# A change to a kernel

A Trainium2 kernel in Tile for eight cores. Each change is traced through the code before it is run; then its result is given, and at the end why.

## The inputs

From the reference program:

~~~python
kernel_name = 'mk_adj_preln_d1_adj_r2_a637f5'
_drawn_inputs = setup_float32
def setup_float32(seed: int=0):
    np.random.seed(seed)
    _w = jnp.asarray
    def _rec_inputs():
        import jax
        import jax.numpy as jnp
        _gk = jax.random.key(0)
        x = -0.0005207 + 1.001 * jax.random.normal(jax.random.fold_in(_gk, 1), (4096, 256), jnp.float32)
        _a = jax.random.bernoulli(jax.random.fold_in(_gk, 2), 0.00390625, (4096, 4096))
        _af = _a.astype(jnp.float32)
        adj = _af
        return (x, adj)
    x, adj = _rec_inputs()
    def _L0_gnn_setup():
        import jax, jax.numpy as jnp
        import numpy as np
        N = 2048
        INPUT_DIM = 256
        KEY_DIM = 64
        OUT_DIM = 256
        N_HEADS = 8
        IDENTITY_BIAS = 0.01
        MASK_VAL = 1e+16
        def _xavier(key, shape, gain=np.sqrt(2.0)):
            std = gain * np.sqrt(2.0 / (shape[-2] + shape[-1]))
            return jax.random.normal(key, shape, dtype=jnp.float32) * np.float32(std)
        key = jax.random.key(0)
        kx, ka, kk, kq, kv, ko = jax.random.split(key, 6)
        node_matrix = jax.random.normal(kx, (N, INPUT_DIM), dtype=jnp.float32)
        adjacency_matrix = jax.random.bernoulli(ka, 0.01, (N, N)).astype(jnp.float32)
        Wks = _xavier(kk, (N_HEADS, INPUT_DIM, KEY_DIM))
        Wqs = _xavier(kq, (N_HEADS, INPUT_DIM, KEY_DIM))
        Wvs = _xavier(kv, (N_HEADS, INPUT_DIM, KEY_DIM))
        Wo = _xavier(ko, (N_HEADS, KEY_DIM, OUT_DIM))
        return {'node_matrix': node_matrix, 'adjacency_matrix': adjacency_matrix, 'Wks': Wks, 'Wqs': Wqs, 'Wvs': Wvs, 'Wo': Wo}
    _L0_gnn_all = _L0_gnn_setup()
    _L0_gnn_in = {k: v for k, v in _L0_gnn_all.items() if k in ('Wks', 'Wqs', 'Wvs', 'Wo')}
    del _L0_gnn_all
    return {'x': x, 'adj': adj, 'L0_gnn_Wks': _L0_gnn_in['Wks'], 'L0_gnn_Wqs': _L0_gnn_in['Wqs'], 'L0_gnn_Wvs': _L0_gnn_in['Wvs'], 'L0_gnn_Wo': _L0_gnn_in['Wo']}
def setup_float32(seed=0):
    import zlib
    import numpy as np
    out = dict(_drawn_inputs(seed))
    spreads = {}
    factors = {}
    for name, (base, spread) in spreads.items():
        noise = np.random.default_rng([zlib.crc32(name.encode()), seed]).standard_normal(out[name].shape)
        drawn = base * np.exp(spread * noise) if base else spread * noise
        out[name] = jnp.asarray(drawn.astype(out[name].dtype))
    for name, factor in factors.items():
        out[name] = (out[name] * factor).astype(out[name].dtype)
    return out
def setup_inputs():
    return {k: jnp.asarray(v).astype(jnp.bfloat16) for k, v in setup_float32(0).items()}
~~~

## The kernel

This version passes the check below.

~~~python
from contextlib import ExitStack
import concourse.bass as bass
import concourse.tile as tile
from concourse import mybir
from concourse.masks import make_identity
BF = mybir.dt.bfloat16
F32 = mybir.dt.float32
ACTF = mybir.ActivationFunctionType
ALU = mybir.AluOpType
AX = mybir.AxisListType
H, D, KD, NQ, NK = 8, 256, 64, 512, 4096
NS = 8
VW = 129
EXP001 = 1.0100501670841680
PBUFS = 11
def input_shard_spec():
    rows = (("core_a", "core_b", "hbm"), None)
    return {"x": rows, "adj": rows}
def kernel(tc, ins, outs):
    with ExitStack() as ctx:
        body(tc, ins, outs, ctx)
def body(tc, ins, outs, ctx):
    nc = tc.nc
    x, adj = ins["x"], ins["adj"]
    wk, wq, wv, wo = (ins["L0_gnn_" + n] for n in ("Wks", "Wqs", "Wvs", "Wo"))
    out = outs[0]
    groups = [list(range(8))]
    const = ctx.enter_context(tc.tile_pool(name="const", bufs=1))
    work = ctx.enter_context(tc.tile_pool(name="work", bufs=2))
    stage = ctx.enter_context(tc.tile_pool(name="stage", bufs=6))
    ppool = ctx.enter_context(tc.tile_pool(name="p", bufs=PBUFS))
    start = ExitStack()
    opsum = start.enter_context(tc.tile_pool(name="start", bufs=8, space=bass.MemoryType.PSUM))
    ctx.enter_context(tc.manual_schedule())
    def after(a, b, reason):
        tc.add_manual_dep(a.ins, b.ins.name,
                          mybir.DependencyInfo(mybir.DependencyClass.Sync, mybir.DependencyReason.DATA),
                          reason=reason)
    x_sb = const.tile([128, 4, D], BF, name="x_sb")
    for t in range(4):
        nc.sync.dma_start(out=x_sb[:, t], in_=x[t * 128:(t + 1) * 128, :])
    wk_sb = const.tile([128, H, 2, KD], BF, name="wk_sb")
    wq_sb = const.tile([128, H, 2, KD], BF, name="wq_sb")
    wv_sb = const.tile([128, H, 2, KD], BF, name="wv_sb")
    rest = []
    def load_w(h0, h1):
        for w_sb, w in ((wk_sb, wk), (wv_sb, wv), (wq_sb, wq)):
            rest.append(nc.sync.dma_start(out=w_sb[:, h0:h1].rearrange("p h c k -> p h (c k)"),
                              in_=w[h0:h1].rearrange("h (p c) k -> p h (c k)", c=2)))
    load_w(0, 2)
    adjn, adj_dma = [], []
    def load_adj(b):
        a = stage.tile([128, 4, NQ], BF, name=f"adjn{b}", tag="stage")
        adj_dma.append(nc.sync.dma_start(
            out=a[:], in_=adj[:, b * NQ:(b + 1) * NQ].rearrange("(t p) c -> p t c", p=128)))
        adjn.append(a)
    for b in range(3):
        load_adj(b)
    epst = const.tile([128, 1], F32, name="epst")
    nc.vector.memset(epst[:], 1e-5)
    warm = const.tile([128, 1], F32, name="warm")
    nc.scalar.activation(out=warm[:], in_=epst[:], func=ACTF.Sqrt)
    spin = const.tile([128, NQ], BF, name="spin")
    nc.vector.memset(spin[:], 0.0)
    sp = opsum.tile([128, NQ], F32, name="sp", tag="o")
    def spins(n):
        for _ in range(n):
            nc.tensor.matmul(sp[:], lhsT=spin[:, 0:128], rhs=spin[:], start=True, stop=True)
    spins(10)
    ident = const.tile([128, 128], BF, name="ident")
    make_identity(nc, ident[:])
    onehot = const.tile([128, 16], F32, name="onehot")
    nc.gpsimd.memset(onehot[:], 0.0)
    nc.gpsimd.memset(onehot[:, 7:8], 1.0)
    mine = const.tile([128, NS], F32, name="mine")
    pid = nc.gpsimd.partition_id()
    nc.gpsimd.tensor_copy(out=mine[:], in_=onehot[:, bass.ds(7 - pid, NS)])
    dtab = const.tile([128, NS, 128], BF, name="dtab")
    for s in range(NS):
        nc.gpsimd.tensor_scalar(out=dtab[:, s], in0=ident[:], scalar1=mine[:, s:s + 1], scalar2=EXP001,
                                op0=ALU.mult, op1=ALU.mult)
    k_loc = [const.tile([128, 512], BF, name=f"kl{g}") for g in range(4)]
    v_loc = [const.tile([128, 4, VW], BF, name=f"vl{g}") for g in range(4)]
    k_all = [const.tile([128, NS, 512], BF, name=f"ka{g}") for g in range(1, 4)]
    k_head = [const.tile([128, NS, 256], BF, name=f"kh{h}") for h in range(2)]
    v_all = [const.tile([128, NS, 4 * VW], BF, name=f"va{g}") for g in range(4)]
    for g in range(4):
        nc.gpsimd.memset(v_loc[g][:, :, 64:65], 1.0)
    stats = const.tile([128, 4, 6], F32, name="stats")
    mv = const.tile([128, 4, 2], F32, name="mv")
    rstd = const.tile([128, 4], F32, name="rstd")
    h_sb = const.tile([128, 4, D], BF, name="h_sb")
    for t in range(4):
        nc.vector.bn_stats(out=stats[:, t], in_=x_sb[:, t])
    for t in range(4):
        nc.vector.bn_aggr(out=mv[:, t], in_=stats[:, t])
    nc.scalar.activation(out=rstd[:], in_=mv[:, :, 1], func=ACTF.Sqrt, bias=epst[:])
    nc.scalar.activation(out=warm[:], in_=epst[:], func=ACTF.Exp)
    nc.vector.reciprocal(out=rstd[:], in_=rstd[:])
    hT = const.tile([128, 2, NQ], BF, name="hT")
    tp = [opsum.tile([128, NQ], BF, name=f"tp{c}", tag="o") for c in range(2)]
    for t in range(4):
        nc.vector.tensor_scalar(out=h_sb[:, t], in0=x_sb[:, t], scalar1=mv[:, t, 0:1], scalar2=rstd[:, t:t + 1],
                                op0=ALU.subtract, op1=ALU.mult)
        hv = h_sb[:, t].rearrange("p (d c) -> p c d", c=2)
        for c in range(2):
            nc.tensor.transpose(tp[c][:, t * 128:(t + 1) * 128], hv[:, c], ident[:])
    nc.vector.tensor_scalar_max(out=hT[:, 0], in0=tp[0][:], scalar1=0.0)
    nc.scalar.activation(out=hT[:, 1], in_=tp[1][:], func=ACTF.Relu)
    qT = const.tile([128, H, NQ], BF, name="qT")
    def copy(eng, out, in_):
        return nc.scalar.copy(out=out, in_=in_) if eng is nc.scalar else eng.tensor_copy(out=out, in_=in_)
    def k_pair(g, eng):
        ps = opsum.tile([128, 2, 256], F32, name="kps", tag="o")
        for hh in range(2):
            for c in range(2):
                for par in range(2):
                    rhs = hT[:, c].rearrange("p (j r i) -> p r j i", j=2, r=2)[:, par]
                    nc.tensor.matmul(ps[par * 64:(par + 1) * 64, hh], lhsT=wk_sb[:, 2 * g + hh, c], rhs=rhs,
                                     start=(c == 0), stop=(c == 1))
        copy(eng, k_loc[g][:], ps[:].rearrange("p h k -> p (h k)"))
    def k_one(h, eng):
        ps = opsum.tile([128, 256], F32, name="k1s", tag="o")
        for c in range(2):
            for par in range(2):
                rhs = hT[:, c].rearrange("p (j r i) -> p r j i", j=2, r=2)[:, par]
                nc.tensor.matmul(ps[par * 64:(par + 1) * 64], lhsT=wk_sb[:, h, c], rhs=rhs,
                                 start=(c == 0), stop=(c == 1))
        return copy(eng, k_loc[0][:, h * 256:(h + 1) * 256], ps[:])
    def v_pair(g, eng):
        ps = opsum.tile([128, 4, 2, 64], F32, name="vps", tag="o")
        for l in range(4):
            for c in range(2):
                nc.tensor.matmul(ps[:, l], lhsT=hT[:, c, l * 128:(l + 1) * 128],
                                 rhs=wv_sb[:, 2 * g:2 * g + 2, c], start=(c == 0), stop=(c == 1))
        o = v_loc[g][:]
        copy(eng, o[:, :, 0:64], ps[:, :, 0])
        return copy(eng, o[:, :, 65:129], ps[:, :, 1])
    def q_head(h, eng):
        ps = opsum.tile([128, NQ], F32, name="qps", tag="o")
        for c in range(2):
            for par in range(2):
                nc.tensor.matmul(ps[par * 64:(par + 1) * 64], lhsT=wq_sb[:, h, c], rhs=hT[:, c],
                                 start=(c == 0), stop=(c == 1))
        if eng is nc.scalar:
            return nc.scalar.mul(out=qT[:, h], in_=ps[:], mul=KD ** -0.5)
        else:
            return nc.vector.tensor_scalar_mul(out=qT[:, h], in0=ps[:], scalar1=KD ** -0.5)
    mT = const.tile([128, 32 * NQ + NQ], BF, name="mT")
    nmask = [0]
    def mask(s, half, eng=None):
        nmask[0] += 1
        ps = opsum.tile([128, 2, NQ], BF, name="mps", tag="o")
        for l in range(2):
            for t in range(4):
                k0 = (2 * half + l) * 128
                nc.tensor.transpose(ps[:, l, t * 128:(t + 1) * 128], adjn[s][:, t, k0:k0 + 128], ident[:])
        o = s * 2048 + half * 1024
        copy(eng or nc.vector, mT[:, o:o + 1024], ps[:].rearrange("p l q -> p (l q)"))
        if half and s > 0:
            diag(s)
    def diag(s):
        o = s * 2048
        dg = mT[:, o:o + 2560].rearrange("p (l q) -> p l q", l=4)[:, :, 0:128]
        nc.vector.tensor_tensor(out=dg, in0=dg, in1=dtab[:, s:s + 1].broadcast_to([128, 4, 128]), op=ALU.max)
    def send(dst, src, sem):
        n = cc.remote_dma_broadcast_einops(dst[:], src, remote_sem=cc.sems[sem], repeat="R p f -> S p R f")
        cc.wait_inc(cc.sems[sem], n, acquire=[dst[:]])
        return cc.last_trigger
    def send_k(g):
        return send(k_all[g - 1], k_loc[g][:], g)
    def send_v(g):
        return send(v_all[g], v_loc[g][:].rearrange("p l k -> p (l k)"), 4 + g)
    def send_kh(h):
        return send(k_head[h], k_loc[0][:, h * 256:(h + 1) * 256], 8 * h)
    wo_sb = const.tile([128, 4, D], BF, name="wo_sb")
    cctx = tc.collective(replica_groups=groups, shared_outs=[t[:] for t in k_head + k_all + v_all], sems=9)
    cc = cctx.__enter__()
    mask(0, 0, nc.scalar)
    k0 = k_one(0, nc.vector)
    send_kh(0)
    for b in range(3, 8):
        load_adj(b)
        after(adj_dma[b], k0, "queue behind the first exchange")
    k_one(1, nc.scalar)
    q_head(0, nc.vector)
    v_pair(0, nc.scalar)
    mask(0, 1, nc.scalar)
    mask(1, 0)
    q_head(1, nc.scalar)
    diag(0)
    start.close()
    spsum = ctx.enter_context(tc.tile_pool(name="s", bufs=2, space=bass.MemoryType.PSUM, reuse_waits="tile"))
    opsum = ctx.enter_context(tc.tile_pool(name="o", bufs=2, space=bass.MemoryType.PSUM, reuse_waits="tile"))
    def load_rest(dep):
        n = len(rest)
        load_w(2, 8)
        rest.append(nc.sync.dma_start(out=wo_sb[:], in_=wo[:, :, :].rearrange("(g h) k o -> (h k) g o", h=2)))
        for d in rest[n:]:
            after(d, dep, "queue behind the first exchange")
    HP = H - 2
    units = [(h, 0, 512, [[kt] for kt in range(a, min(a + 3, 32))]) for h in range(HP) for a in range(0, 32, 3)]
    pieces = [(0, 128), (128, 256), (256, 384), (384, 448), (448, 512)]
    for q0, q1 in pieces:
        k = 512 // (q1 - q0)
        units += [(h, q0, q1, [[2 * k * e + 2 * i + par for i in range(k)] for par in range(2)])
                  for h in (H - 2, H - 1) for e in range(16 // k)]
    onat = [const.tile([128, 4, 128], BF, name=f"onat{g}") for g in range(4)]
    on = [const.tile([128, NQ], BF, name=f"on{g}") for g in range(4)]
    acc = const.tile([128, 4, D], F32, name="acc")
    fin = const.tile([128, 4, D], BF, name="fin")
    o_ps, s_of, p_of = {}, {}, {}
    def kt_of(h, r, s, j):
        if h < 2:
            return k_head[h][r, s, j * 128:j * 128 + 128]
        c0 = (h % 2) * 256 + j * 128
        return k_all[h // 2 - 1][r, s, c0:c0 + 128]
    def qk(n):
        h, q0, q1, bk = units[n]
        w = q1 - q0
        ps = spsum.tile([128, 1536], F32, name="sps", tag="s")
        for i in range(len(bk[0])):
            for k, kts in enumerate(bk):
                s, l = divmod(kts[i], 4)
                par, j = l % 2, l // 2
                r = slice(par * 64, par * 64 + 64)
                nc.tensor.matmul(ps[:, k * 512 + i * w:k * 512 + (i + 1) * w], lhsT=kt_of(h, r, s, j),
                                 rhs=qT[r, h, q0:q1], start=True, stop=True)
        s_of[n] = ps
    def ex(n):
        m = len(units[n][3]) * 512
        p = ppool.tile([128, 1536], BF, name="pt", tag="p")
        e = nc.scalar.activation(out=p[:, :m], in_=s_of.pop(n)[:, :m], func=ACTF.Exp)
        p_of[n] = p
        return e
    def mul(n, eng):
        h, q0, q1, bk = units[n]
        p = p_of[n]
        if q1 - q0 == NQ:
            a, m = bk[0][0], len(bk) * 512
            eng.tensor_tensor(out=p[:, :m], in0=p[:, :m], in1=mT[:, a * NQ:a * NQ + m], op=ALU.mult)
            return
        k = len(bk[0])
        mk = mT[:, :32 * NQ].rearrange("p (e i r q) -> p e r i q", i=k, r=2, q=NQ)[:, bk[0][0] // (2 * k), :, :, q0:q1]
        pf = p[:, :1024].rearrange("p (r i q) -> p r i q", r=2, i=k)
        eng.tensor_tensor(out=pf, in0=pf, in1=mk, op=ALU.mult)
    def pv(n):
        h, q0, q1, bk = units[n]
        g, w = h // 2, q1 - q0
        qw, po, n_t = min(w, 128), q0 % 128, max(w // 128, 1)
        first, last = bk[0][0] == 0, bk[-1][-1] == 31
        if first:
            o_ps[h, q0] = opsum.tile([128, NQ], F32, name="ops", tag="o")
        o = o_ps[h, q0]
        p = p_of.pop(n)
        mms = [(k, i, kt, t) for k, kts in enumerate(bk) for i, kt in enumerate(kts) for t in range(n_t)]
        for k, i, kt, t in mms:
            s, l = divmod(kt, 4)
            c0, c = l * VW + (h % 2) * 64, k * 512 + i * w + t * qw
            nc.tensor.matmul(o[po:po + qw, t * 65:t * 65 + 65], lhsT=p[:, c:c + qw], rhs=v_all[g][:, s, c0:c0 + 65],
                             start=first and (k, i, kt, t) == mms[0], stop=last and (k, i, kt, t) == mms[-1])
        if last:
            norm(h, q0, q1)
        return last
    def tiles(q0, q1):
        po, t0 = q0 % 128, q0 // 128
        return slice(po, po + min(q1 - q0, 128)), slice(t0, t0 + max((q1 - q0) // 128, 1))
    def norm(h, q0, q1):
        pr, ts = tiles(q0, q1)
        n = ts.stop - ts.start
        o = o_ps[h, q0][pr, :n * 65].rearrange("p (t k) -> p t k", k=65)
        sc, vc = (64, 0) if h % 2 == 0 else (0, 1)
        rc = work.tile([128, 4], F32, name="rc")
        nc.vector.reciprocal(out=rc[pr, :n], in_=o[:, :, sc])
        nc.vector.tensor_tensor(out=onat[h // 2][pr, ts, (h % 2) * 64:(h % 2) * 64 + 64], in0=o[:, :, vc:vc + 64],
                                in1=rc[pr, :n].unsqueeze(2).broadcast_to([pr.stop - pr.start, n, 64]), op=ALU.mult)
    def flip(h, q0, q1):
        g = h // 2
        pr, ts = tiles(q0, q1)
        ps = o_ps[h, q0][:].bitcast(BF)
        c = 0
        for t in range(ts.start, ts.stop):
            w = pr.stop - pr.start
            nc.tensor.transpose(ps[:, c:c + w], onat[g][pr, t], ident[pr, pr])
            c += w
        nc.vector.tensor_copy(out=on[g][:, q0:q1], in_=ps[:, :c])
    def proj(g0, g1, q0, q1, key, base, dst):
        pr, ts = tiles(q0, q1)
        n, w = ts.stop - ts.start, pr.stop - pr.start
        ps = o_ps[key][:].rearrange("p (t d) -> p t d", d=D)[pr, 2 - n:]
        for t in range(n):
            for g in range(g0, g1):
                nc.tensor.matmul(ps[:, t], lhsT=on[g][:, q0 + t * w:q0 + t * w + w], rhs=wo_sb[:, g],
                                 start=(g == g0), stop=(g == g1 - 1))
        nc.vector.tensor_add(out=dst[pr, ts], in0=ps, in1=base[pr, ts])
    every = [stage.tile([128, NS, D], BF, name=f"every{i}", tag="stage") for i in range(4)]
    ov = out[:, :].rearrange("(r t p) d -> p r t d", r=8, p=128)
    def send_rows(i):
        q0, q1 = pieces[i]
        pr, ts = tiles(q0, q1)
        e = every[ts.start][pr]
        n = cc.remote_dma_broadcast_einops(e, fin[pr, ts.start], remote_sem=cc.sems[i], repeat="R p f -> S p R f")
        cc.wait_inc(cc.sems[i], n, acquire=[e])
        nc.sync.dma_start(out=ov[pr, :, ts.start], in_=e)
    todo = [(t, True, mask, 1 + i // 2, i % 2) for i, t in enumerate((0, 0, 1, 1, 2, 2, 3, 4, 4, 5, 6, 7, 7), 1)]
    todo += [(2, False, send_v, 0), (2, False, send_kh, 1)]
    for i, g in ((13, 1), (24, 2), (44, 3)):
        todo += [(i, True, k_pair, g, nc.vector), (i + 1, True, v_pair, g, nc.vector),
                 (i + 1, False, send_k, g), (i + 1, False, send_v, g)]
    todo += [(i, True, q_head, h, nc.vector) for i, h in ((18, 2), (27, 3), (33, 4), (37, 5), (49, 6), (56, 7))]
    todo.sort(key=lambda e: e[0])
    live = set()
    done = {}
    def at(i, f, *a):
        done.setdefault(i, []).append((f, a))
    def extras(i):
        for f, a in done.get(i, []):
            f(*a)
    N = len(units)
    tail0 = 11 * HP
    im = ip = 0
    for i in range(N + 12):
        if i == tail0:
            cctx.__exit__(None, None, None)
            cctx = tc.collective(replica_groups=groups, shared_outs=[e[:] for e in every], sems=len(pieces))
            cc = cctx.__enter__()
        if i == 0:
            qk(0)
        if i + 1 < N:
            qk(i + 1)
        if i < N:
            e = ex(i)
            if i == 3:
                load_rest(e)
        if i < tail0:
            extras(i)
        bank = 0
        while todo and todo[0][0] <= i:
            if todo[0][1]:
                if bank == 2 or len(live) > 1:
                    break
                bank += 1
            e = todo.pop(0)
            e[2](*e[3:])
        if i < tail0:
            mlag = 1 if i < 14 else 0
            plag = min(9, max(3, 9 - (i - 10) // 3))
        else:
            mlag, plag = 0, 2 if i < N else 0
        while im <= min(i - mlag, N - 1) and units[im][3][-1][-1] < 4 * (nmask[0] // 2):
            mul(im, nc.gpsimd if (im % 5 in (1, 3) if im < 20 else im % 7 == 2 and im < N - 18) else nc.vector)
            im += 1
        while ip <= min(i - plag, im - 1):
            h, q0, q1, _ = units[ip]
            if h not in live:
                live.add(h)
            if pv(ip):
                if h == 7:
                    at(i + 1, flip, h, q0, q1)
                    at(i + 2, proj, 3, 4, q0, q1, (h, q0), acc, fin)
                    at(i + 2, send_rows, pieces.index((q0, q1)))
                elif h == 6:
                    pass
                elif h % 2 == 1:
                    at(i + 2, flip, h, 0, 512)
                if h == 5:
                    at(i + 4, proj, 0, 3, 0, 256, (5, 0), x_sb, acc)
                    at(i + 6, proj, 0, 3, 256, 512, (5, 0), x_sb, acc)
                at(i + (0 if h % 2 == 0 else 6 if h == 5 else 2), live.discard, h)
                if h % 2 == 0:
                    live.discard(h)
            ip += 1
        if i >= tail0:
            extras(i)
    assert not todo
    cctx.__exit__(None, None, None)
~~~

## The check

Each version is built for the chip and then run in the instruction-level simulator with its race detector on. The run must end, and the outputs must be finite and agree with the reference within bounds. A version can fail by a data race, a semaphore race, a deadlock, NaN or inf, wrong values, a read of memory that it has not written, or a refusal by the build. The simulator fills memory that was never written with NaN and refuses most reads of bytes that still belong to an earlier tile. Tile gives a tile its slot at its first write; tiles of one tag take their slots in the order in which the code first writes them, while other ready work may be reordered; a deadlock over slots is found when the kernel is built.

## Change 1, to the kernel above

~~~diff
--- before.py
+++ after.py
@@ -346,7 +346,7 @@
             mlag = 1 if i < 14 else 0
             plag = min(9, max(3, 9 - (i - 10) // 3))
         else:
-            mlag, plag = 0, 2 if i < N else 0
+            mlag, plag = 0, 2 if i < N - 1 else 1 if i < N else 0
         while im <= min(i - mlag, N - 1) and units[im][3][-1][-1] < 4 * (nmask[0] // 2):
             mul(im, nc.gpsimd if (im % 5 in (1, 3) if im < 20 else im % 7 == 2 and im < N - 18) else nc.vector)
             im += 1
@@ -366,9 +366,7 @@
                 if h == 5:
                     at(i + 4, proj, 0, 3, 0, 256, (5, 0), x_sb, acc)
                     at(i + 6, proj, 0, 3, 256, 512, (5, 0), x_sb, acc)
-                at(i + (0 if h % 2 == 0 else 6 if h == 5 else 2), live.discard, h)
-                if h % 2 == 0:
-                    live.discard(h)
+                at(i + (1 if h % 2 == 0 else 7 if h == 5 else 3), live.discard, h)
             ip += 1
         if i >= tail0:
             extras(i)
~~~

### Trace

1. Hunks.
 - Hunk 1: the tail lag `plag` is 2 for i < N-1, 1 at i = N-1, and 0 from N on. It touches the step at which `pv` emits its matmuls, the PSUM tag "o" (2 slots) and the "p" tiles.
 - Hunk 2: `live.discard` runs through `at` only, at i+1 for even heads, i+7 for h = 5, i+3 for other odd heads. The immediate discard is gone. It touches the `live` set, which gates `todo`.

2. Sizes. Six heads give 11 units each, so `tail0` = 66. Pieces of 128 columns have k = 4 and 8 units over two heads; pieces of 64 have k = 8 and 4 units. N = 66 + 24 + 8 = 98. Piece 3 (384..448) is units 90,91 (h6) and 92,93 (h7). Piece 4 is 94,95 (h6) and 96,97 (h7).

3. What moves in hunk 1? At i = 97, `while ip <= min(i - plag, im - 1)` formerly ended at unit 95 and now ends at 96. At i = 98 it formerly emitted 96 and 97, now 97 alone. Is unit 96 ready? With `mlag` 0, im reaches 98 at step 97, so `mul(96)` and `ex(96)` were emitted at step 96. Its p tile is in `p_of`. Closed.

4. Does unit 96 find a slot of "o"? It is `first` for (7,448), so it opens a new tile. `pv(93)` closed (7,384) at step 95; its `flip` is at 96 and `proj` at 97. For i >= tail0, `extras(i)` follows the pv loop, so that `proj`, which writes `o_ps[key]`, is now emitted after `pv(96)`. If (7,448) had to take the slot of (7,384), PE would wait on its own later matmuls: a deadlock.

5. Which slots are held then? (7,384) holds one. (6,448) opened at step 96 and holds the other; `pv(95)` at step 97 is its last and calls `norm`, whose `tensor_tensor` is the tile's final access (h = 6 has no flip or proj). That is emitted before `pv(96)`. The slot of (6,448) can therefore be freed by instructions already ahead. Would the allocator pick it, rather than rotate? The printed schedule already needs this: h5 ends at step 67 and its second `proj` is at 73, yet (7,0) opens with unit 70 at step 72, while h5 holds one slot and (6,0), normed at 71, leaves the other. Slots come from a free pool, so (7,448) takes the slot of (6,448).

6. Is there a cross-engine cycle? PE `pv(96)` waits for VectorE `norm(6,448)`, which sits behind `mul(97)`. That needs `ex(97)`, which needs `qk(97)`, emitted on PE at step 96. All precede `pv(96)`. The later `proj` needs the flip copy from step 96. No cycle.

7. Do accumulations disturb each other? The group of unit 96 stays open while `proj(7,384)` issues with `start`. The Trainium skill's PSUM page limits the clearing by `first_mm` to one bank and its written quadrants. The two tiles occupy different banks, so unit 97 still adds to 96's sums. Engine collisions need one bank too; the banks differ.

8. The finish: `pv(97)` remains at step 98, so flip is at 99, proj and `send_rows(4)` at 100, below N + 12 = 110. `send_rows(3)` remains at 97. Collective semaphores and their counts do not move.

9. Hunk 2, even heads. Before `tail0`, `extras` precedes the todo loop. h0 ends at step 17 (plag 7). The old immediate discard was seen by the todo at 18; the new one runs in `extras(18)`, still ahead of that todo. Same effect; likewise h2 (35) and h4 (57).

10. Odd heads. h1 ends with unit 21 at step 25 (plag 4); h2 starts at 26. At step 27 `live` is {1,2}, so `len(live) > 1` now breaks the todo loop, and `q_head(3)`, due at 27, moves to 28. Is qT for h3 then late? Its first unit is 33, and `qk(33)` is emitted at step 32. Closed. `q_head(3)` finds the slot of h1, whose flip is at 27.

11. h3 ends at step 46 and h4 starts at 47, so step 48 is newly blocked. Nothing falls due there: items are at 44, 45 and 49. h5 ends at 67, after the last item (q_head(7), 56). `assert not todo` holds. In the tail a discard of an absent or re-added head is harmless, as only todo reads `live`.

12. Weighing. The delayed discards shift only `q_head(3)`, by one step with four to spare. The riskiest access is the first write of (7,448) ahead of `proj` on (7,384); it closes because `norm(h, q0, q1)` of (6,448) is already emitted and frees the other slot. The forecast is that the version passes.

Verdict before the run: it passes the check (chance of passing: 88 in 100).

### Result

The version passed the check.

## Why change 1 passed

A near version deadlocked:

~~~text
concourse.bass_interp.DeadlockException: Deadlock detected!
Tile ops_2754 (needed by I-2755, InstMatmult from kernel.py::260) is waiting for a slot of tag 'o' of pool 'o' (bufs=2); all of that tag's slots are held by ops_2569, ops_2718.
If the tiles on a line above must be live at the same time, raise bufs= for their tag or give some of them another tag.
Core 0, ins I-2756, InstMatmult from kernel.py::260 deadlocked waiting for instruction I-2755, InstMatmult from kernel.py::260 to start in instruction I-2756
Core 0, ins I-2757, InstMatmult from kernel.py::260 deadlocked waiting for instruction I-2756, InstMatmult from kernel.py::260 to start in instruction I-2757
[cut]
~~~

From that version to this one:

~~~diff
--- before.py
+++ after.py
@@ -201,5 +201,5 @@
     HP = H - 2
     units = [(h, 0, 512, [[kt] for kt in range(a, min(a + 3, 32))]) for h in range(HP) for a in range(0, 32, 3)]
-    pieces = [(0, 128), (128, 256), (256, 384), (384, 448), (448, 480), (480, 512)]
+    pieces = [(0, 128), (128, 256), (256, 384), (384, 448), (448, 512)]
     for q0, q1 in pieces:
         k = 512 // (q1 - q0)
~~~

The easiest place to break is step 97. There the new `1 if i < N` lag emits `pv(95)` and `pv(96)` together, before `extras(97)` emits `proj` on the tile of (7,384). That tile still holds one of the two slots of tag `o`.

With the last piece `(448, 512)`, `pv(95)` continues the tile of (6,448), opened at step 96. It then emits `norm(h, q0, q1)`, that tile's last access. Only `pv(96)` opens a tile, (7,448), and it can take the slot that `norm` frees. The later `proj` waits for nothing behind it.

The near version differs only in `pieces`. With 32 columns each unit is both first and last for its head and piece, and N is still 98. At step 97 `pv(95)` opens (7,448) in the slot freed by (6,448), and `pv(96)` must open (6,480) as well. Both slots then belong to h7 tiles whose `flip` or `proj` is emitted later, so PE waits on matmuls behind itself.

The message gives the tag `o`, `bufs=2` and two holders, `ops_2569` and `ops_2718`. They are likely (7,384) and (7,448), with `ops_2754` likely (6,480). The deciding rule, two slots each kept until the tile's last access, comes from the message and the code.

On a chip. No chip run of this version is shown, and a pass in the simulator leaves that open.

The trace in hindsight. The forecast was right. Steps 4 and 5 decided it: they set the new tile of unit 96 against the late `proj` and found the slot freed by `norm` of (6,448). The recount agrees: 66 + 24 + 8 = 98 units, `pv(93)` at step 95, `pv(95)` and `pv(96)` at step 97, and `q_head(3)` moved from 27 to 28.

Step 11 has one false phrase, "only todo reads `live`": `if h not in live:` in the `pv` loop reads it too. That read only guards an `add`, so the conclusion stands.

Step 5's "Slots come from a free pool" rested on inference from the passing schedule. The pass and the near version's deadlock both fit it.

To carry over. When a lag shrinks so that two units' `pv` calls fall in one step ahead of deferred `flip` and `proj` calls, count how many tiles of the two-slot tag that step opens and which held tile has already had its last access emitted.
